# A change to a kernel

A Trainium2 kernel in raw Bass. Each change is traced through the code before it is run; then its result is given, and at the end why.

## The inputs

The reference program's inputs, by name, type and shape:

~~~text
L0_attn_hidden_states: float32 [2, 512, 256]
L0_attn_Wq: float32 [256, 2048]
L0_attn_Wk: float32 [256, 2048]
L0_attn_Wv: float32 [256, 2048]
L0_attn_Wo: float32 [2048, 256]
L0_attn_bo: float32 [256]
L0_ffn_router_w: float32 [256, 8]
L0_ffn_gate_w: float32 [8, 256, 256]
L0_ffn_up_w: float32 [8, 256, 256]
L0_ffn_down_w: float32 [8, 256, 256]
L0_ffn_shared_gate_w: float32 [256, 256]
L0_ffn_shared_up_w: float32 [256, 256]
L0_ffn_shared_down_w: float32 [256, 256]
L1_attn_Wqkv: float32 [256, 384]
L1_attn_bqkv: float32 [384]
L1_attn_Wo: float32 [256, 256]
L1_attn_bo: float32 [256]
L1_ffn_router_w: float32 [256, 8]
L1_ffn_gate_w: float32 [8, 256, 256]
L1_ffn_up_w: float32 [8, 256, 256]
L1_ffn_down_w: float32 [8, 256, 256]
L1_ffn_shared_gate_w: float32 [256, 256]
L1_ffn_shared_up_w: float32 [256, 256]
L1_ffn_shared_down_w: float32 [256, 256]
~~~

## The kernel

This version passes the check below. Parts that the changes do not touch are left out, as marked.

~~~python
from contextlib import ExitStack
import concourse.bass as bass
from concourse import mybir
F32 = mybir.dt.float32
F32R = mybir.dt.float32r
BF16 = mybir.dt.bfloat16
I32 = mybir.dt.int32
U32 = mybir.dt.uint32
ALU = mybir.AluOpType
ACT = mybir.ActivationFunctionType
AX = mybir.AxisListType
P = 128
B, S, D = 2, 512, 256
NT = B * S // P
TB = S // P
KC = D // P
EPS = 1e-5
BLOCKS = 4
INNER = 2048
SL = 512
NS = INNER // SL
CH = SL // P
HC = 64
NORMS = SL // HC
E, F = 8, 256
FC = F // P
NR = NT + E - 1
# ... lines 28 to 33 stand in the diff
    return u if u < NSF else u - NR
NQ, NKV, HD = 32, 8, 8
GH = NQ // NKV
QKV = HD * (NQ + 2 * NKV)
KEND = HD * (NQ + NKV)
HW = 32
NKT = B * NKV // GH
Q_AT, K_AT, LO_AT = (0, 1), (0, 2), (2, 1)
MAXAT, MAXN = 3 * HD, 3
VW = 32
NG = B * NKV
SCALE = float(1.0 / HD ** 0.5)
def build(nc, a, out):
    ctx = ExitStack()
    with ctx:
        def sem(name):
            return ctx.enter_context(nc.semaphore(name))
        def at(name, shape, dt, where):
            n = 1
            for d in shape[1:]:
                n *= d
            size = n * (2 if dt == BF16 else 4)
            t = nc.alloc_sbuf_tensor_at(name, shape, dt, offset=where[0])
            where[0] += (size + 31) // 32 * 32
            assert where[0] <= LIMIT, (name, where[0], LIMIT, here[0])
            return t
        base = nc.sbuf_base
        LIMIT = nc.sbuf_usable_end
        ctx.enter_context(nc.sbuf_tensor("arena", [P, (LIMIT - base - 256) // 4], F32))
        here = [(base + 31) // 32 * 32]
        x = at("x", [P, NT, D], F32, here)
        in_xn = [here[0]]
        xn_id = at("xn_id", [P, NT, D + 2], F32, here)
        xn = xn_id[:, :, 0:D]
        in_xT = [here[0]]
        xT = at("xT", [P, KC, B * S], F32, here)
        in_y, l1_in_y = [here[0]], [here[0]]
        y = at("y", [P, NT, D], F32, here)
        ident = at("ident", [P, P], F32, here)
        ones = at("ones", [P, P], F32, here)
        onesb = at("onesb", [P, P], BF16, here)
        below = at("below", [P, P], BF16, here)
        same_head = at("same_head", [P, P], F32, here)
        pick_r = at("pick_r", [P, CH, P], F32R, here)
        pick_q = at("pick_q", [P, NORMS, TB], F32, here)
        pick_row = at("pick_row", [P, NORMS], F32, here)
        lo_rows4 = at("lo_rows4", [P, TB], F32, here)
        lo_rows = at("lo_rows", [P, 1], F32, here)
        lo_sign = at("lo_sign", [P, 1], F32, here)
# ... lines 83 to 89 stand in the diff
        stat = at("stat", [P, NT, 6], F32, here)
        mv = at("mv", [P, NT, 2], F32, here)
        var = [at(f"var{i}", [P, NT], F32, here) for i in range(2)]
        nmean = [at(f"nmean{i}", [P, NT], F32, here) for i in range(2)]
        rstd = [at(f"rstd{i}", [P, NT], F32, here) for i in range(2)]
# ... lines 95 to 101 stand in the diff
        l0 = [here[0]]
        xT_hi = at("xT_hi", [P, KC, B * S], F32R, in_xT)
        xT_lo = at("xT_lo", [P, KC, B * S], F32R, in_y)
        xn_hi = at("xn_hi", [P, NT, D], F32R, l0)
        xn_lo = at("xn_lo", [P, NT, D], F32R, l0)
        wk_f, wq_f, wv_f = (at(n, [P, KC, SL], F32, l0) for n in ("wk_f", "wq_f", "wv_f"))
        wo_f = at("wo_f", [P, CH, D], F32, l0)
        wk_hi, wk_lo, wq_hi, wq_lo = (at(n, [P, KC, SL], F32R, l0) for n in ("wk_hi", "wk_lo", "wq_hi", "wq_lo"))
        k_hi = [at(f"k_hi{b}", [P, TB, SL], F32R, l0) for b in range(B)]
# ... lines 111 to 118 left out
        ksum = [at(f"ksum{b}", [P, SL], F32, w) for b, w in enumerate((in_xn, l0))]
        ksum_t = at("ksum_t", [P, 2, SL], F32, l0)
        nk = [at(f"nk{b}", [P, CH * 34], F32, in_xn) for b in range(B)]
        rec = at("rec", [P, P], F32, in_xn)
        rec_hi = at("rec_hi", [P, P], F32R, in_xn)
        rec_sgn = at("rec_sgn", [P, P], F32, in_xn)
        rec2 = [at(f"rec2_{b}", [P, SL], F32R, w) for b, w in enumerate((in_xn, l0))]
        me = [here[0]]
# ... lines 127 to 132 stand in the diff
        sg = [at(f"sg{i}", [P, F], F32, me) for i in range(2)]
# ... lines 134 to 141 stand in the diff
        hot = at("hot", [P, NT, E], BF16, me)
        last_max = at("last_max", [P, NT], F32, me)
        cnt = at("cnt", [P, E], F32, me)
# ... lines 145 to 158 stand in the diff
        kT = [at(f"kT{n}", [P, S], F32R, l1) for n in range(NKT)]
        l1[0] = max(l1[0], me[0])
        qs = [at(f"qs{b}", [P, TB, NQ, HW], F32, l1) for b in range(B)]
        ks = [at(f"ks{b}", [P, TB, NKV, HW], F32, l1) for b in range(B)]
        vals = at("vals", [P, NT, NKV, VW], F32, l1)
        bqkv, bqkv_in = (at(n, [P, QKV], F32, l1) for n in ("bqkv", "bqkv_in"))
        wqkv_in = at("wqkv_in", [P, KC, QKV], F32, l1)
        wqkv = at("wqkv", [P, KC, QKV], F32, l1)
        wo1 = at("wo1", [P, KC, D], F32, l1)
        mx = [at(f"mx{i}", [P, TB, GH], F32, l1) for i in range(2)]
        mr = [at(f"mr{i}", [P, TB, GH], F32, l1) for i in range(2)]
        mp = at("mp", [P, MAXN, TB * GH], BF16, l1)
        dn = at("dn", [P, TB, GH], F32, l1)
        qT1 = [at(f"qT1_{i}", [P, S], F32R, l1_in_y) for i in range(2)]
# ... lines 173 to 180 stand in the diff
        const_casts = sem("const_casts")
        zeroed = sem("zeroed")
        var_ready, rstd_ready = ([sem(f"{n}_{of}") for of in "xy"] for n in ("var_ready", "rstd_ready"))
# ... lines 184 to 186 left out
        numbered = sem("numbered")
# ... lines 188 to 191 left out
        w_hi_ready, w_lo_ready = ({n: sem(f"w_{p}_{n}") for n in "kq"} for p in ("hi", "lo"))
        split_hi, split_lo, xT_lo_ready = sem("split_hi"), sem("split_lo"), sem("xT_lo_ready")
        product = sem("product")
# ... lines 195 to 200 left out
        y_ready = sem("y_ready")
        pool_chain = sem("pool_chain")
        def per_layer(name):
            return [sem(f"{name}{l}") for l in range(2)]
# ... lines 205 to 211 stand in the diff
        xg_loaded = [[sem(f"xg_loaded{l}_{i}") for i in range(NXG)] for l in range(2)]
        xgT_made, xgT_ready = per_layer("xgT_made"), per_layer("xgT_ready")
        gu_made, silu_ready, h_ready = per_layer("gu_made"), per_layer("silu_ready"), per_layer("h_ready")
        hT_made, hT_ready = per_layer("hT_made"), per_layer("hT_ready")
        d_made, yr_ready = per_layer("d_made"), per_layer("yr_ready")
# ... lines 217 to 252 left out
        def made(s, n):
            return PRODUCTS.index((s, n)) + 1
# ... lines 255 to 261 left out
        def load(eng, dst, src, s):
            return eng.dma_start(dst, src).then_inc(s, 16)
        def sync_program(sp):
# ... lines 265 to 268 left out
            rows = a["L0_attn_Wo"].rearrange("(j p) n -> p j n", p=P)
            stage = {"k": wk_f, "q": wq_f, "v": wv_f, "o": wo_f}
            for s in range(NS):
                if s:
                    sp.wait_ge(w_hi_ready["k"], s)
                    sp.wait_ge(w_lo_ready["k"], s)
                load(sp, stage["k"][:], cols["k"][:, :, s * SL:(s + 1) * SL], w_loaded["k"])
                if s:
                    sp.wait_ge(w_hi_ready["q"], s)
                    sp.wait_ge(w_lo_ready["q"], s)
                load(sp, stage["q"][:], cols["q"][:, :, s * SL:(s + 1) * SL], w_loaded["q"])
                if s:
                    sp.wait_ge(product, made(s - 1, ("KV", 1, 0)))
                load(sp, stage["v"][:], cols["v"][:, :, s * SL:(s + 1) * SL], w_loaded["v"])
                if s:
# ... lines 284 to 289 stand in the diff
            for t in range(NT):
                sp.wait_ge(x_summed, (BLOCKS - 1) * NT + t + 1)
                sp.dma_start(out.rearrange("b (t p) d -> p (b t) d", p=P)[:, t, :], x[:, t, :]).then_inc(stored, 16)
            sp.wait_ge(stored, 16 * NT)
        def small_loads(sp):
            for dst, name in ((bo0, "L0_attn_bo"), (bo1, "L1_attn_bo")):
                load(sp, dst[:], a[name].partition_broadcast(P), small_loaded)
# ... lines 297 to 307 stand in the diff
            if l:
                sp.wait_ge(gu_made[0], NU)
                sp.wait_ge(d_made[0], NU)
            for i, n in enumerate(("gate", "up")):
                load(sp, shared_gu[:, :, i * F:(i + 1) * F], a[f"{pre}shared_{n}_w"].rearrange("(c p) f -> p c f", p=P),
# ... lines 313 to 331 stand in the diff
                load(sp, wqkv_in[:], a["L1_attn_Wqkv"].rearrange("(c p) n -> p c n", p=P), l1_loaded)
                load(sp, bqkv_in[:], a["L1_attn_bqkv"].partition_broadcast(P), l1_loaded)
# ... lines 334 to 342 stand in the diff
            count = [0]
            def link(ins):
                count[0] += 1
                ins.then_inc(pool_chain, 1)
                pool.wait_ge(pool_chain, count[0])
            def weight_lo(n, s):
                full, hi, lo = {"k": (wk_f, wk_hi, wk_lo), "q": (wq_f, wq_hi, wq_lo)}[n]
                if s:
# ... lines 351 to 357 stand in the diff
            g.affine_select(out=ident[:], in_=ident[:], compare_op=ALU.not_equal, fill=1.0, base=0,
                            pattern=[[-1, P]], channel_multiplier=1).then_inc(consts, 1)
            tables(pool, link)
# ... lines 361 to 373 left out
        def tables(pool, link):
            g = nc.gpsimd
            link(g.memset(below[:], 1.0))
            g.affine_select(out=below[:], in_=below[:], compare_op=ALU.is_gt, fill=0.0, base=0,
                            pattern=[[1, P]], channel_multiplier=-1).then_inc(consts, 1)
            link(g.memset(up_to[:], 1.0))
            g.affine_select(out=up_to[:], in_=up_to[:], compare_op=ALU.is_ge, fill=0.0, base=0,
                            pattern=[[1, E], [-1, E]], channel_multiplier=0).then_inc(consts, 1)
# ... lines 382 to 389 stand in the diff
                g.memset(router[l][:], 0.0).then_inc(consts, 1)
            for zero in (kv[0], kv[1], rec2[1]):
                g.memset(zero[:].bitcast(F32), 0.0).then_inc(rec_zeroed, 1)
        def pool_rstd(pool, of, p, half):
            sl = slice(half * TB, (half + 1) * TB)
            n = 2 * p + half
            pool.wait_ge(consts, 3)
            pool.wait_ge(var_ready[of], 2 * (n + 1))
            nc.gpsimd.tensor_tensor(rstd[of][:, sl], var[of][:, sl], mhalf[:, sl], ALU.pow).then_inc(rstd_ready[of], 1)
            pool.wait_ge(rstd_ready[of], 2 * n + 1)
            nc.gpsimd.tensor_tensor(shift[of][:, sl], nmean[of][:, sl], rstd[of][:, sl],
                                    ALU.mult).then_inc(rstd_ready[of], 1)
# ... lines 402 to 412 left out
        def order_heads(pool):
            g = nc.gpsimd
            pool.wait_ge(l1_loaded, 48)
            rows = [(wqkv[:, c], wqkv_in[:, c]) for c in range(KC)] + [(bqkv[:], bqkv_in[:])]
# ... lines 417 to 423 left out
        def pool_l0(pool, link, weight_lo):
            g = nc.gpsimd
            for half in range(2):
                sl = slice(half * TB, (half + 1) * TB)
                pool.wait_ge(split_hi, half + 1)
                g.tensor_tensor(xn_lo[:, sl], xn[:, sl], xn_hi[:, sl].bitcast(F32), ALU.subtract).then_inc(split_lo, 1)
# ... lines 430 to 435 left out
            for s in range(NS):
                for b in range(B):
                    pool.wait_ge(dve_done, dve_through(s, ("K", b, TB - 1)))
                    hi, lo = k_hi[b][:].bitcast(F32), k_lo[b][:].bitcast(F32)
                    if s:
                        pool.wait_ge(product, made(s - 1, ("S", b, 0)))
                    if s or b:
                        pool.wait_ge(ksum_ready, s * B + b)
# ... lines 444 to 448 left out
                    g.tensor_tensor(ksum[b][:], ksum_t[:, 0], ksum_t[:, 1], ALU.add).then_inc(ksum_ready, 1)
                if s + 1 < NS:
                    weight_lo("k", s + 1)
                    weight_lo("q", s + 1)
            for b in range(B):
                for j in range(CH):
                    pool.wait_ge(q_hi_ready, ((NS - 1) * B + b) * CH + j + 1)
                    g.tensor_tensor(q_lo[b][:, j], q[b][:, j], q_hi[b][:, j].bitcast(F32),
# ... lines 457 to 476 stand in the diff
                pool.wait_ge(yr_ready[l], NSF + r + 1)
                g.indirect_dma_start(routed_y[l][:, :], bass.IndirectOffsetOnAxis(
                    ap=xg[r % NXG][:, D:D + 1].bitcast(U32), axis=0), yr[r % 4][:], None).then_inc(yr_stored[l][r % 4], 16)
# ... lines 480 to 482 left out
        def vector_program(dve):
            v = nc.vector
            count = [0]
            def link(ins):
                count[0] += 1
                ins.then_inc(dve_chain, 1)
                dve.wait_ge(dve_chain, count[0])
# ... lines 490 to 494 left out
            dve.wait_ge(consts, 4)
            by_row = ident[:].rearrange("p (t q r) -> p r t q", t=TB, r=NORMS)
            v.tensor_reduce(pick_q[:], by_row[:, :, :, 0:2], AX.X, ALU.add).then_inc(const_casts, 1)
            v.tensor_reduce(lo_rows4[:], ident[:].rearrange("p (t r) -> p t r", t=TB)[:, :, NORMS:2 * NORMS], AX.X,
                            ALU.add).then_inc(const_casts, 1)
            dve.wait_ge(const_casts, 2)
            v.tensor_reduce(pick_row[:], pick_q[:], AX.X, ALU.add).then_inc(const_casts, 1)
            v.tensor_reduce(lo_rows[:], lo_rows4[:], AX.X, ALU.add).then_inc(const_casts, 1)
            dve.wait_ge(const_casts, 4)
            v.tensor_scalar(lo_sign[:], lo_rows[:], 2.0, -1.0, ALU.mult, ALU.add).then_inc(const_casts, 1)
            for i in range(2):
                for j in range(2):
                    v.memset(same_head[i * HC:(i + 1) * HC, j * HC:(j + 1) * HC], float(i == j)).then_inc(const_casts, 1)
            def tile_stats(src, t):
                mark(v.bn_stats(stat[:, t, :], src[:, t, :]))
            def close_stats(of, half):
                settle()
                sl = slice(half * TB, (half + 1) * TB)
# ... lines 513 to 515 left out
                v.tensor_scalar(var[of][:, sl], mv[:, sl, 1], EPS, None, ALU.add).then_inc(var_ready[of], 1)
                v.tensor_scalar(nmean[of][:, sl], mv[:, sl, 0], -1.0, None, ALU.mult).then_inc(var_ready[of], 1)
            def y_tiles(p, tiles, make_y):
                for t in tiles:
                    make_y(t)
                for t in tiles:
                    dve.wait_ge(y_ready, p * NT + t + 1)
# ... lines 523 to 544 left out
            def normalise_x(p, half):
                dve.wait_ge(rstd_ready[0], 2 * (2 * p + half) + 1)
                for t in range(half * TB, (half + 1) * TB):
                    v.tensor_scalar(xn[:, t, :], x[:, t, :], mv[:, t, 0:1], rstd[0][:, t:t + 1], ALU.subtract,
                                    ALU.mult).then_inc(xn_ready[half], 1)
# ... lines 550 to 610 left out
        def dve_l0(dve, link, mark, settle, first_batch):
# ... lines 612 to 615 left out
            for s, n in BY_DVE:
                kind, b, i = n
                pt = bank(s, n)
                if (s, kind, b) == (0, "S", 0):
                    v.tensor_copy(pick_r[:].rearrange("p j (h c) -> p (j h) c", c=HC),
                                  pick_row[:].unsqueeze(2).to_broadcast([P, NORMS, HC])).then_inc(const_casts, 1)
                if kind in ("K", "KVO"):
                    dve.wait_ge(act_done, act_through(s, n))
                else:
                    dve.wait_ge(product, made(s, n))
# ... lines 626 to 628 left out
                if kind == "K":
                    if s:
                        dve.wait_ge(ksum_ready, (s - 1) * B + b + 1)
# ... lines 632 to 647 left out
                elif kind == "N":
# ... lines 649 to 653 left out
                    for t in range(TB):
                        rows, cols = slice(t * 32, (t + 1) * 32), slice(t * P, (t + 1) * P)
                        v.scalar_tensor_tensor(rec2[b][rows, cols], rec[rows, :], lo_rows[rows, 0:1], rec_sgn[rows, :],
                                               ALU.mult, ALU.subtract).then_inc(rec_ready, 1)
# ... lines 658 to 671 left out
        def dve_moe(dve, link, l, normalise_x):
            v = nc.vector
            def gated(u):
                r = routed(u)
                dve.wait_ge(silu_ready[l], u + 1)
                if u >= 2:
                    dve.wait_ge(hT_made[l], u - 1)
                up = ps[2 + u % 2][:, F:2 * F]
                if r is None:
                    ins = v.tensor_tensor(h[u % 2][:], sg[u % 2][:], up, ALU.mult)
                else:
                    ins = v.scalar_tensor_tensor(h[u % 2][:], up, xg[r % NXG][:, D + 1:D + 2], sg[u % 2][:], ALU.mult, ALU.mult)
                ins.then_inc(h_ready[l], 1)
            def take_down(u):
                dve.wait_ge(d_made[l], u + 1)
                r = routed(u)
                if r is not None and r >= 4:
                    dve.wait_ge(yr_stored[l][r % 4], 16 * (r // 4))
                dst = y_shared[:, shared_tile(u), :] if r is None else yr[r % 4][:]
# ... lines 691 to 734 stand in the diff
            for i in range(3, NU + 2):
                if i < NU:
                    gated(i)
                take_down(i - 2)
# ... lines 739 to 741 left out
            def moe_y(t):
                if t % 2 == 0:
                    dve.wait_ge(gathered[l][t // 2], 16)
                v.tensor_tensor(y[:, t, :], y[:, t, :], y_shared[:, t, :], ALU.add).then_inc(y_ready, 1)
            return moe_y
        def scalar_program(act):
# ... lines 748 to 753 left out
            def weight_hi(n, s):
                full, hi = {"k": (wk_f, wk_hi), "q": (wq_f, wq_hi)}[n]
                if s:
                    act.wait_ge(product, made(s - 1, (n.upper(), 1, TB - 1)))
                    act.wait_ge(w_lo_ready[n], s)
                act.wait_ge(w_loaded[n], 16 * (s + 1))
                nc.scalar.activation(hi[:], full[:], ACT.Copy).then_inc(w_hi_ready[n], 1)
            def normalise(p, half):
                act.wait_ge(rstd_ready[0], 2 * (2 * p + half + 1))
                for t in range(half * TB, (half + 1) * TB):
                    nc.scalar.activation(xn[:, t, :], x[:, t, :], ACT.Identity, bias=shift[0][:, t:t + 1],
                                         scale=rstd[0][:, t:t + 1]).then_inc(xn_ready[half], 1)
# ... lines 766 to 780 left out
            for s, n in PRODUCTS:
                kind, b, i = n
                pt = bank(s, n)
                if (s, n) in BY_ACT:
                    act.wait_ge(product, made(s, n))
                    if kind == "K":
                        if s:
                            act.wait_ge(ksum_ready, (s - 1) * B + b + 1)
# ... lines 789 to 791 left out
                    elif kind == "Q":
                        if s:
                            act.wait_ge(q_lo_ready, ((s - 1) * B + b) * CH + i + 1)
# ... lines 795 to 818 left out
        def act_moe(act, l, turn):
            def silu(u):
# ... lines 821 to 825 left out
                nc.scalar.activation(sg[u % 2][:], ps[2 + u % 2][:, 0:F], ACT.Silu, **kw).then_inc(silu_ready[l], 1)
            def copy_h(u):
                act.wait_ge(hT_made[l], u + 1)
                if u >= 2:
                    act.wait_ge(d_made[l], u - 1)
                nc.scalar.activation(hT[u % 2][:], ps[4 + u % 2][:, 0:F].rearrange("p (c n) -> p c n", c=FC),
                                     ACT.Copy).then_inc(hT_ready[l], 1)
            def copy_rows(r):
                act.wait_ge(xgT_made[l], r + 1)
                if r >= 2:
# ... lines 836 to 849 stand in the diff
                    silu(i)
                copy_h(i - 1)
                for r in rows_at_unit(i):
                    copy_rows(r)
        def rows_at_unit(i):
            return [0, 1] if i == NSF - 1 else [i + 2 - NSF] if NSF <= i and i + 2 - NSF < NR else []
        def tensor_program(pe):
            mm = nc.tensor.matmul
            def turn_x(p, parts):
                if p == 0:
                    pe.wait_ge(consts, 4)
                for i in parts:
                    bank_no = TURN_X[p][i]
                    if bank_no in TURN_X[p][:i]:
                        pe.wait_ge(xT_ready, 4 * p + TURN_X[p].index(bank_no) + 1)
                    for t in (2 * i, 2 * i + 1):
                        pe.wait_ge(xn_ready[t // TB], TB * p + t % TB + 1)
                        for c in range(KC):
                            last = nc.tensor.transpose(ps[bank_no][:, c * 256 + t % 2 * P:c * 256 + (t % 2 + 1) * P],
                                                       xn[:, t, c * P:(c + 1) * P], ident[:])
                    last.then_inc(xT_made, 1)
# ... lines 871 to 874 left out
        def pe_l0(pe, turn_x):
            mm = nc.tensor.matmul
            turn_x(0, range(2))
            def out_mm(s, b, t, j):
                o = acc[b][t // 2][:, t % 2 * D:(t % 2 + 1) * D]
                tok = slice(t * P, (t + 1) * P)
                return split_mm(o, (q_hi[b][:, j, tok], q_lo[b][:, j, tok]), (kvo_hi[b][:, j], kvo_lo[b][:, j]),
                                start=(s == 0 and j == 0 and t % 2 == 0), stop=(s == NS - 1 and j == CH - 1),
                                skip_group_check=True)
            for s, n in STREAM:
                kind, b, i = n
                if kind == "OUT":
                    if i % 2 == 0:
                        pe.wait_ge(dve_done, dve_through(s, ("KVO", b, i // 2)))
                    pe.wait_ge(q_lo_ready, (s * B + b) * CH + i + 1)
                    for t in range(TB):
                        last = out_mm(s, b, t, i)
                        if s == NS - 1 and i == CH - 1 and t % 2:
                            last.then_inc(out_done, 1)
# ... lines 894 to 902 left out
                if kind == "K":
                    if (s, b, i) == (0, 0, 1):
                        turn_x(0, range(2, 4))
                    if (b, i) == (0, 0):
                        pe.wait_ge(w_lo_ready["k"], s + 1)
# ... lines 908 to 913 left out
                elif kind == "Q":
                    if (b, i) == (0, 0):
                        pe.wait_ge(w_lo_ready["q"], s + 1)
# ... lines 917 to 920 left out
                elif kind == "G":
# ... lines 922 to 924 left out
                    for t in range(TB):
                        pe.wait_ge(dve_done, dve_through(s, ("K", b, t)))
                        last = split_mm(pt[:], (xn_hi[:, b * TB + t, ch], xn_lo[:, b * TB + t, ch]),
                                        (k_hi[b][:, t], k_lo[b][:, t]), t == 0, t == TB - 1)
                elif kind == "S":
                    pe.wait_ge(ksum_ready, s * B + b + 1)
                    for j in range(CH):
                        last = mm(pt[:, j * P:(j + 1) * P], ksum[b][:, j * P:(j + 1) * P], ones[:], start=True, stop=True)
                elif kind == "KV":
                    pe.wait_ge(w_loaded["v"], 16 * (s + 1))
                    pe.wait_ge(act_done, act_through(s, ("G", b, KC - 1)))
                    for j in range(CH):
                        for c in range(KC):
                            for h in range(2):
                                ch = slice(j * P + h * HC, j * P + (h + 1) * HC)
                                last = mm(pt[h * HC:(h + 1) * HC, j * HC:(j + 1) * HC], wv_f[:, c, ch], kx[:, c, ch],
                                          start=(c == 0), stop=(c == KC - 1), skip_group_check=True)
                elif kind == "N":
                    pe.wait_ge(dve_done, dve_through(s, ("S", b, 0)))
                    pe.wait_ge(act_done, act_through(s, ("Q", b, CH - 1)))
                    for j in range(CH):
                        for t in range(TB):
                            last = mm(pt[t * 32:(t + 1) * 32, 0:P], nk[b][:, j * 32:(j + 1) * 32],
                                      q[b][:, j, t * P:(t + 1) * P], start=(j == 0), stop=(j == CH - 1),
                                      skip_group_check=True)
                elif kind == "KVO":
                    pe.wait_ge(w_loaded["o"], 16 * (s + 1))
                    pe.wait_ge(dve_done, dve_through(s, ("KV", b, 0)))
                    for j in (2 * i, 2 * i + 1):
                        last = mm(pt[:, j % 2 * D:(j % 2 + 1) * D], kv[b][:, j], wo_f[:, j], start=True, stop=True)
                else:
                    pe.wait_ge(rec_ready, (s * B + b + 1) * TB)
                    if (s, b, i) == (0, 0, 0):
                        pe.wait_ge(const_casts, CASTS)
                    last = mm(pt[:], pick_r[:, i], rec2[b][:], start=True, stop=True)
                last.then_inc(product, 1)
        def pe_moe(pe, l, turn_x):
            mm = nc.tensor.matmul
            p = 2 * l + 1
            if l == 0:
                pe.wait_ge(small_loaded, SMALL)
            def logits(half):
# ... lines 967 to 990 stand in the diff
                if u >= 2:
                    pe.wait_ge(h_ready[l], u - 1)
                if r is None:
# ... lines 994 to 997 left out
                    for c in range(KC):
                        last = mm(ps[2 + u % 2][:], xT[:, c, t * P:(t + 1) * P], shared_gu[:, c],
                                  start=(c == 0), stop=(c == KC - 1))
                else:
                    if r == 0:
                        pe.wait_ge(moe_w[l], 16 * 3 * E)
                    pe.wait_ge(xgT_ready[l], r + 1)
                    for c in range(KC):
                        last = mm(ps[2 + u % 2][:], xgT[r % 2][:, c], w_gu[:, bass.ds(experts[r], 1), c, :],
                                  start=(c == 0), stop=(c == KC - 1))
                last.then_inc(gu_made[l], 1)
            def turn_h(u):
# ... lines 1010 to 1012 left out
                for c in range(FC):
                    last = nc.tensor.transpose(ps[4 + u % 2][:, c * P:(c + 1) * P], h[u % 2][:, c * P:(c + 1) * P], ident[:])
                last.then_inc(hT_made[l], 1)
            def turn_rows(r):
                pe.wait_ge(xg_loaded[l][r % NXG], 16 * (r // NXG + 1))
                if r >= 2:
                    pe.wait_ge(xgT_ready[l], r - 1)
                for c in range(KC):
                    last = nc.tensor.transpose(ps[r % 2][:, c * P:(c + 1) * P], xg[r % NXG][:, c * P:(c + 1) * P], ident[:])
                last.then_inc(xgT_made[l], 1)
# ... lines 1023 to 1031 stand in the diff
                    last = mm(ps[6 + u % 2][:, 0:D], hT[u % 2][:, c], w, start=(c == 0), stop=(c == FC - 1))
                last.then_inc(d_made[l], 1)
            experts = {}
            turn_x(p, range(2))
            pe.wait_ge(y_ready, p * NT)
# ... lines 1037 to 1050 stand in the diff
                if i <= NU:
# ... lines 1052 to 1058 stand in the diff
        STEPS = NG * TB
        LAG = 6
        PROJ_AT = STEPS
        PROJ_BANK = [ps[2]] * TB + ps[TB:NT]
        QKV_BANK = (4, 5, 6, 7, 3, 4, 6, 6)
# ... lines 1064 to 1066 left out
        AV_BANK, TURN_BANK = 6, 7
# ... lines 1068 to 1413 left out
~~~

## The check

Each version is built for the chip and then run in the instruction-level simulator with its race detector on. The run must end, and the outputs must be finite and agree with the reference within bounds. A version can fail by a data race, a semaphore race, a deadlock, NaN or inf, wrong values, a read of memory that it has not written, or a refusal by the build. The simulator fills memory that was never written with NaN and refuses most reads of bytes that still belong to an earlier tile.

## Change 1, to the kernel above

~~~diff
--- before.py
+++ after.py
@@ -28,6 +28,8 @@
 NSF = 6
 NXG = 8
 NU = NT + NR
+REGION = B * S
+UNUSED = E * REGION
 def routed(u):
     return u - NSF if NSF <= u < NSF + NR else None
 def shared_tile(u):
@@ -83,7 +85,7 @@
         up_to = at("up_to", [P, E, E], F32, here)
         rows_at = at("rows_at", [P, NT], F32, here)
         tile_no = at("tile_no", [P, 16], F32, here)
-        pad_no = at("pad_no", [P, NR, 2], U32, here)
+        row_base = at("row_base", [P, E], F32, here)
         rank_key = at("rank_key", [P, E], F32, here)
         mhalf = at("mhalf", [P, NT], F32, here)
         warm = at("warm", [P, 1], F32, here)
@@ -95,7 +97,7 @@
         shift = [at(f"shift{i}", [P, NT], F32, here) for i in range(2)]
         bo0 = at("bo0", [P, D], F32, here)
         bo1 = at("bo1", [P, D], F32, here)
-        zeros = at("zeros", [P, D], F32, here)
+        pad_row = at("pad_row", [P, D + 2], F32, here)
         router = [at(f"router{l}", [P, KC, 32], F32, here) for l in range(2)]
         shared_gu = at("shared_gu", [P, KC, 2 * F], F32, here)
         shared_d = at("shared_d", [P, FC, D], F32, here)
@@ -127,6 +129,7 @@
         w_gu = at("w_gu", [P, E, KC, 2 * F], F32, me)
         in_wd = me[0]
         w_d = at("w_d", [P, E, FC, D], F32, me)
+        l1 = [me[0]]
         y_shared = at("y_shared", [P, NT, D], F32, me)
         xg = [at(f"xg{i}", [P, D + 2], F32, me) for i in range(NXG)]
         xgT = [at(f"xgT{i}", [P, KC, P], F32, me) for i in range(2)]
@@ -134,8 +137,7 @@
         h = [at(f"h{i}", [P, F], F32, me) for i in range(2)]
         hT = [at(f"hT{i}", [P, FC, P], F32, me) for i in range(2)]
         yr = [at(f"yr{i}", [P, D], F32, me) for i in range(4)]
-        lgT = at("lgT", [P, 2 * P], F32, me)
-        lg = at("lg", [P, NT, E], F32, me)
+        lgT = [at(f"lgT{i}", [P, 2 * P], F32, me) for i in range(2)]
         best = at("best", [P, NT], F32, me)
         half_score = at("half_score", [P, NT], F32, me)
         hot_f = at("hot_f", [P, NT, E], F32, me)
@@ -145,14 +147,15 @@
         cmp = at("cmp", [P, E, E], F32, me)
         tiles_of = at("tiles_of", [P, E], F32, me)
         tiles_end = at("tiles_end", [P, E], F32, me)
-        row0 = at("row0", [P, E], F32, me)
         place = at("place", [P, NT, E], F32, me)
         slot_f = at("slot_f", [P, NT], F32, me)
+        first_tile = at("first_tile", [P, 16], F32, me)
+        row_f = at("row_f", [P, 16], F32, me)
+        row = at("row", [P, 16], I32, me)
         slot = at("slot", [P, NT], U32, me)
         past = at("past", [P, 16, E], F32, me)
         expert_f = at("expert_f", [P, 16], F32, me)
         expert = at("expert", [P, 16], I32, me)
-        l1 = [here[0]]
         pr = [at(f"pr{i}", [P, GH, S], F32, l1) for i in range(3)]
         qkv = at("qkv", [P, NT, QKV], F32, l1)
         oT = at("oT", [P, S], F32, l1)
@@ -173,8 +176,8 @@
         qT2 = [at(f"qT2_{i}", [P, S], F32R, l1_in_y) for i in range(2)]
         psum = ctx.enter_context(nc.psum_tensor("psum", [P, 8 * 512], F32))
         ps = [psum[:, i * 512:(i + 1) * 512] for i in range(8)]
-        sorted_x = [nc.dram_tensor(f"sorted_x{l}", [NR * P, D + 2], F32).ap() for l in range(2)]
-        routed_y = [nc.dram_tensor(f"routed_y{l}", [NR + B * S, D], F32).ap() for l in range(2)]
+        sorted_x = [nc.dram_tensor(f"sorted_x{l}", [UNUSED + P, D + 2], F32).ap() for l in range(2)]
+        routed_y = [nc.dram_tensor(f"routed_y{l}", [P + B * S, D], F32).ap() for l in range(2)]
         x_loaded = [sem(f"x_loaded{i}") for i in range(NT // 2)]
         small_loaded = sem("small_loaded")
         consts = sem("consts")
@@ -205,7 +208,7 @@
         moe_w, shared_w = per_layer("moe_w"), per_layer("shared_w")
         lgT_ready, logits_made = per_layer("lgT_ready"), per_layer("logits_made")
         hot_ready, rank_made = per_layer("hot_ready"), per_layer("rank_made")
-        rank_read, logits_read = per_layer("rank_read"), per_layer("logits_read")
+        rank_read = per_layer("rank_read")
         slot_ready, expert_ready = per_layer("slot_ready"), per_layer("expert_ready")
         best_ready, score_ready, score_put = per_layer("best_ready"), per_layer("score_ready"), per_layer("score_put")
         scattered = per_layer("scattered")
@@ -284,6 +287,22 @@
                     sp.wait_ge(product, made(s - 1, ("KVO", 1, 1)))
                 load(sp, stage["o"][:], rows[:, s * CH:(s + 1) * CH, :], w_loaded["o"])
             small_loads(sp)
+            shared_loads(sp, 0)
+            pad_rows(sp, 0)
+            sp.wait_ge(w_hi_ready["q"], NS)
+            sp.wait_ge(w_lo_ready["q"], NS)
+            for e in (4, 5):
+                expert_gate_up(sp, 0, e)
+            sp.wait_ge(product, made(NS - 1, ("Q", 1, CH - 1)))
+            for e in range(E):
+                expert_down(sp, 0, e)
+            sp.wait_ge(product, made(NS - 1, ("G", 1, KC - 1)))
+            for e in range(4):
+                expert_gate_up(sp, 0, e)
+            sp.wait_ge(product, made(NS - 1, ("KV", 1, 0)))
+            expert_gate_up(sp, 0, 6)
+            sp.wait_ge(product, made(NS - 1, ("KVO", 1, 1)))
+            expert_gate_up(sp, 0, 7)
             for p in range(1, BLOCKS):
                 if p != 2:
                     sp_moe(sp, p // 2)
@@ -297,11 +316,16 @@
             sp.wait_ge(consts, N_CONSTS)
             for l in range(2):
                 load(sp, router[l][:, :, 0:E], a[f"L{l}_ffn_router_w"].rearrange("(c p) n -> p c n", p=P), small_loaded)
-            for l in range(2):
-                for i in range(NR):
-                    load(sp, sorted_x[l][i * P:(i + 1) * P, 0:D], zeros[:], zeroed)
-                sp.dma_start(sorted_x[l].rearrange("(r p) d -> p r d", p=P)[:, :, D:D + 2],
-                             pad_no[:].bitcast(F32), allow_slow_non_contiguous=True).then_inc(zeroed, 16)
+        def pad_rows(sp, l):
+            n = UNUSED // P + 1
+            load(sp, sorted_x[l].rearrange("(r p) d -> p r d", p=P), pad_row[:].unsqueeze(1).to_broadcast([P, n, D + 2]),
+                 zeroed)
+        def expert_gate_up(sp, l, e):
+            for i, n in enumerate(("gate", "up")):
+                load(sp, w_gu[:, e, :, i * F:(i + 1) * F],
+                     a[f"L{l}_ffn_{n}_w"][e].rearrange("(c p) f -> p c f", p=P), moe_w[l])
+        def expert_down(sp, l, e):
+            load(sp, w_d[:, e], a[f"L{l}_ffn_down_w"][e].rearrange("(c p) f -> p c f", p=P), moe_w[l])
         SMALL = 16 * 4
         def shared_loads(sp, l):
             pre = f"L{l}_ffn_"
@@ -313,19 +337,13 @@
                      shared_w[l])
             load(sp, shared_d[:], a[f"{pre}shared_down_w"].rearrange("(c p) f -> p c f", p=P), shared_w[l])
         def sp_moe(sp, l):
-            pre = f"L{l}_ffn_"
-            shared_loads(sp, l)
-            sp.wait_ge(y_ready, (2 * l + 1) * NT)
-            for e in range(E):
-                for i, n in enumerate(("gate", "up")):
-                    load(sp, w_gu[:, e, :, i * F:(i + 1) * F], a[f"{pre}{n}_w"][e].rearrange("(c p) f -> p c f", p=P),
-                         moe_w[l])
-                load(sp, w_d[:, e], a[f"{pre}down_w"][e].rearrange("(c p) f -> p c f", p=P), moe_w[l])
+            sp.wait_ge(expert_ready[l], 2)
             sp.wait_ge(scattered[l], 16 * NT)
             def fetch(r):
                 if r >= NXG:
                     sp.wait_ge(yr_stored[l][(r - NXG) % 4], 16 * ((r - NXG) // 4 + 1))
-                load(sp, xg[r % NXG][:], sorted_x[l][r * P:(r + 1) * P, :], xg_loaded[l][r % NXG])
+                at_row = sp.value_load(row[0:1, r:r + 1], min_val=0, max_val=UNUSED)
+                load(sp, xg[r % NXG][:], sorted_x[l][bass.ds(at_row, P), :], xg_loaded[l][r % NXG])
             for r in range(NR):
                 fetch(r)
             if l == 0:
@@ -334,9 +352,15 @@
                 load(sp, wo1[:], a["L1_attn_Wo"].rearrange("(c p) n -> p c n", p=P), l1_loaded)
             for i in range(4):
                 sp.wait_ge(yr_stored[l][i], 16 * len([r for r in range(NR) if r % 4 == i]))
-            rows = routed_y[l][NR:, :].rearrange("(t p) d -> p t d", p=P)
+            rows = routed_y[l][P:, :].rearrange("(t p) d -> p t d", p=P)
             for t in range(0, NT, 2):
                 load(sp, y[:, t:t + 2, :], rows[:, t:t + 2, :], gathered[l][t // 2])
+            if l == 0:
+                shared_loads(sp, 1)
+                for e in range(E):
+                    expert_gate_up(sp, 1, e)
+                    expert_down(sp, 1, e)
+                pad_rows(sp, 1)
         N_CONSTS = 13
         def gpsimd_program(pool):
             g = nc.gpsimd
@@ -351,7 +375,8 @@
                     pool.wait_ge(product, made(s - 1, (n.upper(), 1, TB - 1)))
                 pool.wait_ge(w_hi_ready[n], s + 1)
                 g.tensor_tensor(lo[:], full[:], hi[:].bitcast(F32), ALU.subtract).then_inc(w_lo_ready[n], 1)
-            g.memset(zeros[:], 0.0).then_inc(consts, 1)
+            g.iota(row_base[:], pattern=[[REGION, E]], base=0, channel_multiplier=0,
+                   allow_small_or_imprecise_dtypes=True).then_inc(consts, 1)
             g.memset(ones[:], 1.0).then_inc(consts, 1)
             g.memset(mhalf[:], -0.5).then_inc(consts, 1)
             link(g.memset(ident[:], 0.0))
@@ -382,8 +407,8 @@
             kw = dict(channel_multiplier=0, allow_small_or_imprecise_dtypes=True)
             g.iota(rows_at[:], pattern=[[P, NT]], base=0, **kw).then_inc(consts, 1)
             g.iota(tile_no[:], pattern=[[1, 16]], base=0, **kw).then_inc(consts, 1)
-            link(g.memset(pad_no[:].bitcast(F32), 0.0))
-            g.iota(pad_no[:, :, 0:1], pattern=[[1, NR], [0, 1]], base=0, channel_multiplier=0).then_inc(consts, 1)
+            link(g.memset(pad_row[:], 0.0))
+            g.iota(pad_row[:, D:D + 1].bitcast(U32), pattern=[[0, 1]], base=0, channel_multiplier=1).then_inc(consts, 1)
             g.iota(rank_key[:], pattern=[[-1, E]], base=E, **kw).then_inc(consts, 1)
             g.memset(onesb[:], 1.0).then_inc(consts, 1)
             for l in range(2):
@@ -457,20 +482,21 @@
                                     ALU.subtract).then_inc(q_lo_ready, 1)
         def pool_moe(pool, l):
             g = nc.gpsimd
-            g.iota(xn_id[:, :, D:D + 1].bitcast(U32), pattern=[[P, NT], [0, 1]], base=NR,
+            g.iota(xn_id[:, :, D:D + 1].bitcast(U32), pattern=[[P, NT], [0, 1]], base=P,
                    channel_multiplier=1).then_inc(numbered, 1)
             pool.wait_ge(numbered, l + 1)
-            pool.wait_ge(zeroed, 16 * 2 * (NR + 1))
+            pool.wait_ge(zeroed, 16 * (l + 1))
             for half in range(2):
+                sl = slice(half * TB, (half + 1) * TB)
                 pool.wait_ge(xn_ready[half], (2 * l + 2) * TB)
-            pool.wait_ge(score_ready[l], 1)
-            g.tensor_scalar(xn_id[:, :, D + 1:D + 2], half_score[:].unsqueeze(2), 0.5, 0.5, ALU.mult,
-                            ALU.add).then_inc(score_put[l], 1)
-            pool.wait_ge(score_put[l], 1)
-            pool.wait_ge(slot_ready[l], 1)
-            for t in range(NT):
-                g.indirect_dma_start(sorted_x[l][:, :], bass.IndirectOffsetOnAxis(ap=slot[:, t:t + 1], axis=0),
-                                     xn_id[:, t, :], None).then_inc(scattered[l], 16)
+                pool.wait_ge(score_ready[l], half + 1)
+                g.tensor_scalar(xn_id[:, sl, D + 1:D + 2], half_score[:, sl].unsqueeze(2), 0.5, 0.5, ALU.mult,
+                                ALU.add).then_inc(score_put[l], 1)
+                pool.wait_ge(score_put[l], half + 1)
+                pool.wait_ge(slot_ready[l], half + 1)
+                for t in range(half * TB, (half + 1) * TB):
+                    g.indirect_dma_start(sorted_x[l][:, :], bass.IndirectOffsetOnAxis(ap=slot[:, t:t + 1], axis=0),
+                                         xn_id[:, t, :], None).then_inc(scattered[l], 16)
             if l == 0:
                 pool_l1(pool)
             for r in range(NR):
@@ -691,44 +717,57 @@
                 v.tensor_copy(dst, ps[6 + u % 2][:, 0:D]).then_inc(yr_ready[l], 1)
             def complete(t):
                 v.tensor_scalar(x[:, t, :], x[:, t, :], shift[1][:, t:t + 1], None, ALU.add).then_inc(x_summed, 1)
+            def copy_logits(half):
+                dve.wait_ge(logits_made[l], 2 * half + 1)
+                v.tensor_copy(lgT[half][0:2 * 32, :], ps[6 + half][0:2 * 32, 0:2 * P]).then_inc(lgT_ready[l], 1)
+            def choose(half):
+                sl = slice(half * TB, (half + 1) * TB)
+                lg = ps[6 + half][:, 2 * P:3 * P].rearrange("p (i j m) -> p j i m", i=2, j=2)[:, :, :, 0:E]
+                four = hot_f[:, sl].rearrange("p (j i) e -> p j i e", i=2)
+                top = best[:, sl].rearrange("p (j i) -> p j i", i=2)
+                dve.wait_ge(logits_made[l], 2 * half + 2)
+                v.tensor_reduce(top, lg, AX.X, ALU.max).then_inc(best_ready[l], 1)
+                dve.wait_ge(best_ready[l], half + 1)
+                link(v.tensor_tensor(four, lg, top.unsqueeze(3).to_broadcast([P, 2, 2, E]), ALU.is_ge))
+                link(v.tensor_tensor(hot_f[:, sl], hot_f[:, sl], rank_key[:].unsqueeze(1).to_broadcast([P, TB, E]), ALU.mult))
+                link(v.tensor_reduce(last_max[:, sl], hot_f[:, sl], AX.X, ALU.max))
+                v.tensor_tensor(hot[:, sl], hot_f[:, sl], last_max[:, sl].unsqueeze(2).to_broadcast([P, TB, E]),
+                                ALU.is_equal).then_inc(hot_ready[l], 1)
+            def slots(half):
+                sl = slice(half * TB, (half + 1) * TB)
+                dve.wait_ge(rank_made[l], half + 1)
+                link(v.tensor_tensor(place[:, sl], ps[half][:, 0:TB * E].rearrange("p (t e) -> p t e", e=E),
+                                     row_base[:].unsqueeze(1).to_broadcast([P, TB, E]), ALU.add))
+                link(v.tensor_tensor(place[:, sl], place[:, sl], hot[:, sl], ALU.mult))
+                link(v.tensor_reduce(slot_f[:, sl], place[:, sl], AX.X, ALU.add))
+                v.tensor_copy(slot[:, sl], slot_f[:, sl]).then_inc(slot_ready[l], 1)
+            copy_logits(0)
+            normalise_x(2 * l + 1, 1)
             gated(0)
-            normalise_x(2 * l + 1, 1)
+            choose(0)
             gated(1)
-            dve.wait_ge(logits_made[l], 1)
-            v.tensor_copy(lgT[:], ps[7][:, 0:2 * P]).then_inc(lgT_ready[l], 1)
-            dve.wait_ge(logits_made[l], 2)
-            v.tensor_copy(lg[:].rearrange("p (j i) e -> p i j e", i=2),
-                          ps[7][:, 2 * P:4 * P].rearrange("p (i j m) -> p i j m", i=2, j=4)[:, :, :, 0:E]
-                          ).then_inc(logits_read[l], 1)
-            dve.wait_ge(logits_read[l], 1)
-            v.tensor_reduce(best[:], lg[:], AX.X, ALU.max).then_inc(best_ready[l], 1)
-            dve.wait_ge(best_ready[l], 1)
-            link(v.tensor_tensor(hot_f[:], lg[:], best[:].unsqueeze(2).to_broadcast([P, NT, E]), ALU.is_ge))
-            link(v.tensor_tensor(hot_f[:], hot_f[:], rank_key[:].unsqueeze(1).to_broadcast([P, NT, E]), ALU.mult))
-            link(v.tensor_reduce(last_max[:], hot_f[:], AX.X, ALU.max))
-            link(v.tensor_tensor(hot_f[:], hot_f[:], last_max[:].unsqueeze(2).to_broadcast([P, NT, E]), ALU.is_equal))
-            v.tensor_copy(hot[:], hot_f[:]).then_inc(hot_ready[l], 1)
-            dve.wait_ge(rank_made[l], 1)
-            counts = ps[7][:, NT * E:(NT + 1) * E]
-            link(v.tensor_copy(place[:], ps[7][:, 0:NT * E].rearrange("p (t e) -> p t e", e=E)))
-            v.tensor_copy(cnt[:], counts).then_inc(rank_read[l], 1)
+            copy_logits(1)
+            slots(0)
+            choose(1)
+            slots(1)
+            v.tensor_copy(cnt[:], ps[1][:, TB * E:(TB + 1) * E]).then_inc(rank_read[l], 1)
+            take_down(0)
+            gated(2)
             dve.wait_ge(rank_read[l], 1)
             link(v.tensor_tensor(cmp[:], cnt[:].unsqueeze(2).to_broadcast([P, E, NT]),
                                  rows_at[:].unsqueeze(1).to_broadcast([P, E, NT]), ALU.is_gt))
             link(v.tensor_reduce(tiles_of[:], cmp[:], AX.X, ALU.add))
             link(v.tensor_tensor(cmp[:], up_to[:], tiles_of[:].unsqueeze(1).to_broadcast([P, E, E]), ALU.mult))
             link(v.tensor_reduce(tiles_end[:], cmp[:], AX.X, ALU.add))
-            link(v.tensor_tensor(row0[:], tiles_end[:], tiles_of[:], ALU.subtract))
-            link(v.tensor_scalar(row0[:], row0[:], float(P), None, ALU.mult))
-            link(v.tensor_tensor(place[:], place[:], row0[:].unsqueeze(1).to_broadcast([P, NT, E]), ALU.add))
-            link(v.tensor_tensor(place[:], place[:], hot_f[:], ALU.mult))
-            link(v.tensor_reduce(slot_f[:], place[:], AX.X, ALU.add))
-            v.tensor_copy(slot[:], slot_f[:]).then_inc(slot_ready[l], 1)
-            take_down(0)
-            gated(2)
             link(v.tensor_tensor(past[:], tile_no[:].unsqueeze(2).to_broadcast([P, 16, E]),
                                  tiles_end[:].unsqueeze(1).to_broadcast([P, 16, E]), ALU.is_ge))
             link(v.tensor_reduce(expert_f[:], past[:], AX.X, ALU.add))
+            link(v.tensor_tensor(past[:], past[:], tiles_end[:].unsqueeze(1).to_broadcast([P, 16, E]), ALU.mult))
+            link(v.tensor_reduce(first_tile[:], past[:], AX.X, ALU.max))
+            link(v.tensor_tensor(row_f[:], tile_no[:], first_tile[:], ALU.subtract))
+            link(v.scalar_tensor_tensor(row_f[:], expert_f[:], float(REGION // P), row_f[:], ALU.mult, ALU.add))
+            link(v.tensor_scalar(row_f[:], row_f[:], float(P), float(UNUSED), ALU.mult, ALU.min))
+            v.tensor_copy(row[:], row_f[:]).then_inc(expert_ready[l], 1)
             link(v.tensor_scalar(expert_f[:], expert_f[:], float(E - 1), None, ALU.min))
             v.tensor_copy(expert[:], expert_f[:]).then_inc(expert_ready[l], 1)
             dve.wait_ge(rstd_ready[1], 8 * l + 4)
@@ -836,14 +875,18 @@
                     act.wait_ge(gu_made[l], NSF + r - 1)
                 nc.scalar.activation(xgT[r % 2][:], ps[r % 2][:, 0:D].rearrange("p (c n) -> p c n", c=KC),
                                      ACT.Copy).then_inc(xgT_ready[l], 1)
+            def score(half):
+                sl = slice(half * TB, (half + 1) * TB)
+                act.wait_ge(best_ready[l], half + 1)
+                nc.scalar.activation(half_score[:, sl], best[:, sl], ACT.Tanh, scale=0.5).then_inc(score_ready[l], 1)
             silu(0)
             silu(1)
-            copy_h(0)
             turn(2 * l + 1, 2)
             turn(2 * l + 1, 3)
+            copy_h(0)
+            score(0)
             copy_h(1)
-            act.wait_ge(best_ready[l], 1)
-            nc.scalar.activation(half_score[:], best[:], ACT.Tanh, scale=0.5).then_inc(score_ready[l], 1)
+            score(1)
             silu(2)
             for i in range(3, NU + 1):
                 if i < NU:
@@ -967,24 +1010,34 @@
                 for j in (2 * half, 2 * half + 1):
                     pe.wait_ge(xT_ready, 4 * p + j + 1)
                     for c in range(KC):
-                        last = mm(ps[7][j * 32:(j + 1) * 32, 0:2 * P], router[l][:, c], xT[:, c, j * 2 * P:(j + 1) * 2 * P],
-                                  start=(c == 0), stop=(c == KC - 1), skip_group_check=True)
+                        last = mm(ps[6 + half][j % 2 * 32:(j % 2 + 1) * 32, 0:2 * P], router[l][:, c],
+                                  xT[:, c, j * 2 * P:(j + 1) * 2 * P], start=(c == 0), stop=(c == KC - 1),
+                                  skip_group_check=True)
+                last.then_inc(logits_made[l], 1)
+            def turn_logits(half):
+                pe.wait_ge(lgT_ready[l], half + 1)
+                for i in range(2):
+                    last = nc.tensor.transpose(ps[6 + half][:, 2 * P + i * HC:2 * P + (i + 1) * HC],
+                                               lgT[half][0:HC, i * P:(i + 1) * P], ident[0:HC, 0:HC])
+                last.then_inc(logits_made[l], 1)
+            def rank_cols(t):
+                half = min(t, NT - 1) // TB
+                return ps[half][:, (t - half * TB) * E:(t - half * TB + 1) * E]
+            def earlier_ranks():
+                for t in range(TB, NT + 1):
+                    for j in range(TB):
+                        mm(rank_cols(t), onesb[:], hot[:, j], start=(t == TB and j == 0), stop=False,
+                           skip_group_check=True)
+            def ranks(half):
+                pe.wait_ge(hot_ready[l], half + 1)
+                for t in range(half * TB, (half + 1) * TB):
+                    for j in range(half * TB, t):
+                        mm(rank_cols(t), onesb[:], hot[:, j], start=(j == 0 and not half), stop=False, skip_group_check=True)
+                    last = mm(rank_cols(t), below[:], hot[:, t], start=(t == 0), stop=True, skip_group_check=True)
                 if half:
-                    last.then_inc(logits_made[l], 1)
-            def turn_logits():
-                pe.wait_ge(lgT_ready[l], 1)
-                for i in range(2):
-                    last = nc.tensor.transpose(ps[7][:, (2 + i) * P:(3 + i) * P], lgT[:, i * P:(i + 1) * P], ident[:])
-                last.then_inc(logits_made[l], 1)
-            def ranks():
-                pe.wait_ge(hot_ready[l], 1)
-                for t in range(NT):
-                    o = ps[7][:, t * E:(t + 1) * E]
-                    for j in range(t):
-                        mm(o, onesb[:], hot[:, j], start=(j == 0), stop=False)
-                    mm(o, below[:], hot[:, t], start=(t == 0), stop=True)
-                for j in range(NT):
-                    last = mm(ps[7][:, NT * E:(NT + 1) * E], onesb[:], hot[:, j], start=(j == 0), stop=(j == NT - 1))
+                    for j in range(TB, NT):
+                        last = mm(rank_cols(NT), onesb[:], hot[:, j], start=False, stop=(j == NT - 1),
+                                  skip_group_check=True)
                 last.then_inc(rank_made[l], 1)
             def gate_up(u):
                 r = routed(u)
@@ -1023,9 +1076,7 @@
             def down(u):
                 r = routed(u)
                 pe.wait_ge(hT_ready[l], u + 1)
-                if u == 1:
-                    pe.wait_ge(rank_read[l], 1)
-                elif u:
+                if u >= 2:
                     pe.wait_ge(yr_ready[l], u - 1)
                 for c in range(FC):
                     w = shared_d[:, c] if r is None else w_d[:, bass.ds(experts[r], 1), c, :]
@@ -1037,14 +1088,17 @@
             logits(0)
             gate_up(0)
             gate_up(1)
+            turn_logits(0)
+            turn_x(p, range(2, 4))
             turn_h(0)
-            turn_x(p, range(2, 4))
+            logits(1)
             turn_h(1)
+            ranks(0)
+            turn_logits(1)
             down(0)
-            logits(1)
-            turn_logits()
+            earlier_ranks()
             gate_up(2)
-            ranks()
+            ranks(1)
             for i in range(3, NU + 2):
                 if i < NU:
                     gate_up(i)
@@ -1052,7 +1106,7 @@
                     turn_h(i - 1)
                 for r in rows_at_unit(i):
                     if r == 0:
-                        pe.wait_ge(expert_ready[l], 1)
+                        pe.wait_ge(expert_ready[l], 2)
                     experts[r] = pe.value_load(expert[0:1, r:r + 1], min_val=0, max_val=E - 1)
                     turn_rows(r)
                 down(i - 2)
~~~

### Trace

1. Diff, in order.
- Constants `REGION`=1024, `UNUSED`=8192.
- `row_base` replaces `pad_no`, and `pad_row` replaces `zeros`.
- `l1` now starts after `w_d`. There are two `lgT`, `lg` and `row0` go, and `first_tile`, `row_f`, `row` are new.
- `sorted_x` is [8320, 258] and `routed_y` is [128+1024, 256].
- `logits_read` goes.
- SP: layer-0 weights load during the last slice of block 0, layer-1 weights after the gather. `pad_rows` is new, and fetches use a loaded row.
- Pool: new iotas; score and scatter by halves.
- DVE: `copy_logits`, `choose`, `slots` per half, and row arithmetic.
- ACT: `score(half)`, with turns before `copy_h(0)`.
- PE: logits in banks 6/7, ranks in banks 0/1, new order. `down(1)` loses `rank_read`.

2. Space, in bytes. The part up to `l0`: x, xn_id, xT, y take 32832; ident to same_head 2048; pick_r to lo_sign 2304; up_to to warm 480; statistics 512; bo, pad_row, router 3616; shared weights 6144. Total 47936. `w_gu` 32768 and `w_d` 16384 bring it to 97088. pr 24576, qkv 12288, oT 2048 and kT 8192 reach 144192; the `me` tail is about 33 KB, so it is shorter. qs 32768, ks 8192, vals 8192, biases 3072, wqkv pair 6144, wo1 2048 and about 480 of small tiles reach about 205088. The Trainium skill gives about 208 KiB (212992) usable, so on this chain some 7.9 KB remains, less the base. It fits unless the base is large.

3. Do the early weight loads hit live bytes? Offsets in KiB from `l0`: xn_hi 0, xn_lo 8, wk_f 16, wq_f 20, wv_f 24, wo_f 28, wk_hi to wq_lo 32 to 48. Each expert of `w_gu` takes 4 KiB: 0 to 3 lie on xn_hi/lo, 4 on wk_f, 5 on wq_f, 6 on wv_f, 7 on wo_f. `w_d` lies on wk_hi to wq_lo. Experts 4 and 5 follow `w_hi_ready["q"]` and `w_lo_ready["q"]` at NS; `weight_lo("k")` precedes q on Pool, and ACT's order is unseen. `w_d` follows product Q(1,3). Experts 0 to 3 follow G(1,KC-1), 6 follows KV(1,0), 7 follows KVO(1,1). Each matches the last printed reader, given K before Q in a list left out. DMAs on `moe_w`: 16+8=24, equal to 3*E.

4. Layer-1 weights: `shared_loads(sp, 1)` waits for `gu_made[0]` and `d_made[0]` at NU, so PE is done with the old ones. Attention tensors no longer overlap `w_gu`/`w_d`. They now overlap y_shared, xg and yr. qkv covers yr; block 2 needs `gathered`, issued after every `yr_stored`. In block 3, `pe.wait_ge(y_ready, p * NT)` stands ahead of gate_up(0), so sg, h and y_shared are rewritten only after all projections were read. pr0 against `moe_y(4..7)` depends on omitted DVE order; no fault is shown.

5. Logits. `logits(0)` fills ps[6] partitions 0:64, and `lgT[0][0:64]` is copied. Two transposes put 64 columns each at 256 and 320. Column i*64+j*32+m belongs to tile 2j+i, and `"p (i j m) -> p j i m"` matches `(j i)`. PE increments give `logits_made` 1,2,3,4; DVE waits 1,2,3,4 across the halves. Each vector operation has one PSUM input.

6. Ranks. ranks(0) in ps[0]: each t starts with start=True after the previous group is complete. In ps[1], `earlier_ranks` has start only at t=4, j=0, which clears the bank's bits. Tiles 5 to 7 and the count (t=8, columns 32:40) then overwrite on first touch and add afterwards. ranks(1) never starts, so t=7 gets hot[0..6] plus below. The total gets hot[0..7].

7. Banks without the removed wait. down(0) overwrites ps[6] after ranks(0), which waited `hot_ready` 1, after `choose(0)` read it. down(1) overwrites ps[7] after ranks(1), so after `hot_ready` 2. turn_rows(0) and (1) reuse ps[0]/ps[1] behind `expert_ready` 2, after `slots` and the `cnt` copy. Does moving turn_x(2..3) before turn_h(0) collide? `TURN_X` is left out. The old order did not hold parts 2 and 3 clear of the readers of banks 3 and 4, which makes banks 0/1 likely.

8. Deadlock. PE: logits0, gu0, gu1, turn_logits0 (lgT 1), turn_x, turn_h0 (h 1), logits1, turn_h1 (h 2), ranks0 (hot 1), turn_logits1 (lgT 2), down0, gu2, ranks1 (hot 2). DVE: lgT1, normalise, h1, hot1, h2, lgT2, slots0 (rank 1), hot2, slots1 (rank 2), down taken, h3. ACT: silu0, silu1, turns, copy_h0, score0, copy_h1, score1, silu2. Every wait has its increment earlier in this interleaving, so no cycle appears.

9. Rows. With tiles 2,0,1,... tiles_end=2,2,3,...: tile 1 has expert 0, first 0, row 128. Tile 2 has expert 2, first 2, row 16*128=2048, which is 2*REGION. An unused tile has expert 8, row at least 8192, clipped to 8192; `ds(8192, P)` ends at 8320, in bounds. `slot` = rank + 1024e agrees. All values are exact in fp32. `row` is written before the first of the two `expert_ready` increments, and SP waits for 2.

10. Constants. `row_base` takes the place of zeros as the first increment, and DVE waited for consts 4. `pad_row`'s memset is linked before its iota, and SP waits `N_CONSTS`; the count is unchanged. One `zeroed` DMA per layer matches `16 * (l + 1)`, and the second is issued long after the first wait.

11. Pads carry id = partition. Within a tile the ids are unique, since rows start at multiples of 128. But tiles r and r+1 may both scatter to `routed_y` rows 0..127; formerly each tile had its own dump row r. `take_down` orders a store r only after those at least four back, and the skill says DMAs on one queue are not ordered. Is it a caught race? Those rows are never read: the gather starts at `routed_y[l][P:, :]`, so values are safe. The instruction names the whole `routed_y[l][:, :]` in both versions, and the earlier one passed with the same unordered neighbours. A detector that goes by static pattern therefore sees nothing new; one that resolves rows would see write against write. This remains open.

12. Scatter by halves: slot, xn_id and half_score columns of half 0 are disjoint from those written for half 1. `score_put`, `slot_ready` and `xn_ready` close each half.

13. Forecast: ranks, slots, rows and bank reuse close. The riskiest new access is the shared dump rows of `routed_y`, harmless in value through the `[P:, :]` gather. A pass is the likelier result, with a data race as the main alternative.

Verdict before the run: it passes the check (chance of passing: 68 in 100).

### Result

The version failed with a data race.

~~~text
RaceCondition: Single-core race (core 0)
WRITE(routed_y0) without proper synchronization with prior op WRITE(routed_y0) that updates yr_stored0_0 to 16, but this WRITE only waited on yr_stored0_0 >= 0. Both are SDMA packets (numbered per (queue, engine) ring, over the whole run, in the order their producers registered them): prior is packet #8 on SWDGE queue 0 (qPoolDynamic) engine 8; current is packet #10 on SWDGE queue 0 (qPoolDynamic) engine 8: same ring (engine 8), but no packet from #8 up to (not including) #10 carries DMB or WB, and a bit on the later packet itself orders nothing before it. Remedy: DMB or WB on the earlier pack [cut]
Prior Instruction I-1044 :  PL DMACopy out=[dt.float32@routed_y0_set:[[256, 1152], [1, 256]]] in=[dt.float32@yr0_146_set:[[256, 128], [1, 256]], dt.uint32@xg0_130_set+256:[[258, 128], [1, 1]], R[Pool_last_index_1042]] queue=qPoolDynamic mode=Copy oob_is_err=True cce_op=AluOpType.bypass single_packet=False ant_dge_precooked=False  update:S[yr_stored0_0]+=16
Current Instruction I-1052 :  PL DMACopy out=[dt.float32@routed_y0_set:[[256, 1152], [1, 256]]] in=[dt.float32@yr2_148_set:[[256, 128], [1, 256]], dt.uint32@xg2_132_set+256:[[258, 128], [1, 1]], R[Pool_last_index_1050]] queue=qPoolDynamic mode=Copy oob_is_err=True cce_op=AluOpType.bypass single_packet=False ant_dge_precooked=False  update:S[yr_stored0_2]+=16
~~~

## Trying a fix

Step 11 found it: `pad_row` gives every tile's pads the ids 0 to 127, so tiles share dump rows of `routed_y0`. Prior I-1044 stores `yr0` (r=0), current I-1052 stores `yr2` (r=2). Ring order does not order packets #8 and #10; a completion wait must.

~~~diff
--- before.py
+++ after.py
@@ -502,4 +502,6 @@
             for r in range(NR):
                 pool.wait_ge(yr_ready[l], NSF + r + 1)
+                if r:
+                    pool.wait_ge(yr_stored[l][(r - 1) % 4], 16 * ((r - 1) // 4 + 1))
                 g.indirect_dma_start(routed_y[l][:, :], bass.IndirectOffsetOnAxis(
                     ap=xg[r % NXG][:, D:D + 1].bitcast(U32), axis=0), yr[r % 4][:], None).then_inc(yr_stored[l][r % 4], 16)
~~~

Pool issues store r only after store r-1 has landed, so by induction all earlier stores are ordered, repeated fetches of the `UNUSED` tile included. The counts are 16 for r-1 = 0 to 3, then 32, 48 and 64. Each awaited DMA was already issued, so no cycle arises and no space is added. Stores overlap less. The remaining risk is a later fault, likely in reused attention memory or left-out lines, that this race hid. Chance of passing: 77 in 100.

The patched version passed the check.

The run confirms that waiting for the previous store's completion satisfies the checker; the patched version was not run on a chip. The patch cures the unordered writes without separating the rows: `pad_row` still names rows 0 to 127. The price is that no two `routed_y` stores of a layer overlap any more, even where a full tile has no pads. Printed lines show no second place to mend.

## Why change 1 failed

Two DMA writes to the same bytes of a row need an order, or different rows, even when nobody reads the row. The rule comes from the message; the Trainium skill ("DMA: Bandwidth & Descriptors") agrees that a place on the same queue does not order the write of a later DMA after the write of an earlier one; a wait for the full count of the earlier one's completion semaphore does.

Before the change distinct rows gave the protection: the `pad_no` iota gave tile r its own row r, and token ids are unique. On a chip no value should suffer, since the gather reads `routed_y[l][P:, :]` only (not run): the checker alone objects.

The trace in hindsight. Step 11 left the question open, and step 13 leaned to a pass. For a detector that works from the static pattern `routed_y[l][:, :]`, step 11 offered that "the earlier one passed with the same unordered neighbours". That comparison spoke against the static reading: a checker that took the whole pattern and counted write against write would have refused the earlier version too, whereas with a row per tile a checker that resolves indices passes it. Harmless values also do not answer a race check that counts write against write.

A count would have shown the overlap as certain for every routing. The 15 tiles hold 1920 rows for 1024 tokens, so 896 pads fall on 128 rows, seven per row on average. `take_down` orders a store only after those at least four tiles back, so at most four of the 15 tiles are mutually ordered. Step 9 checked that clipped tiles stay in bounds at row 8192, but not that they all then carry the same ids.

Step 2 has a small slip: the small attention tiles add to 416 bytes, so the total is 205024, which changes nothing.

To carry over. When a change alters the destination indices of scatters that nothing orders, count whether two of them can name the same row, dump rows included. The checker here resolves the indices and reports write against write even on rows that are never read.
